# A change to a kernel

A Trainium2 kernel in raw Bass. Each change is traced through the code before it is run; then its result is given, and at the end why.

## The inputs

From the reference program:

~~~python
kernel_name = 'mk_gnn_resnorm_d2_gnn_r8_1fa59f'
~~~

The reference program's inputs, by name, type and shape:

~~~text
x: float32 [6250, 128]
src: int32 [100000]
dst: int32 [100000]
edge_attr_128: float32 [100000, 128]
edge_weight: float32 [100000]
L0_gnn_W1: float32 [128, 128]
L0_gnn_b1: float32 [128]
L0_gnn_W2: float32 [128, 128]
L0_gnn_b2: float32 [128]
L1_gnn_fc_w: float32 [128, 128]
L1_gnn_fc_r_w: float32 [128, 128]
L1_gnn_attn_w: float32 [1, 384]
L1_gnn_loop_w: float32 [128, 128]
~~~

## The kernel

This version passes the check below. Parts that the changes do not touch are left out, as marked.

~~~python
import concourse.bass as bass
from concourse import mybir
from contextlib import ExitStack
FP32 = mybir.dt.float32
BF16 = mybir.dt.bfloat16
I32 = mybir.dt.int32
ALU = mybir.AluOpType
ACT = mybir.ActivationFunctionType
AX = mybir.AxisListType
N, E, D = 6250, 100000, 128
P = 128
W = 128
GT = 8
T = -(-E // P)
G = -(-T // GT)
TC = G * GT
EB = -(-T // P)
FT = E // P
FR = E - FT * P
NB = -(-N // P)
NP = NB * P
NLAST = N - (NB - 1) * P
XW = D + 4
BW = 512
NK = -(-NP // BW)
MARGIN = (W - GT) // 2
R = 21
R0 = 20
NS = 4
NR = 4
ND = 16
NJ = 6
CH = [4] * 23 + [2, 2, 2]
HALO = 3 * P
DOFF = 2 * P
DLEN = DOFF + TC * P + 2 * P
FAR = float(1 << 20)
BIG = 1.0e30
EPS = 1.0e-5
SLOPE = 0.01
assert sum(CH) == G and TC - T < GT
def base(t):
    return min(max(GT * t - MARGIN, 0), NP - W)
def tiles(q):
    return range(q * GT, min((q + 1) * GT, T))
def pieces(t):
    b, out = base(t), []
    for k in range(b // BW, (b + W - 1) // BW + 1):
        lo, hi = max(b, k * BW), min(b + W, (k + 1) * BW)
        out.append((k, lo - k * BW, hi - k * BW, lo - b))
    return out
def blocks(k):
    return range(k * BW // P, min((k + 1) * BW // P, NB))
FIRST = [min(t for t in range(T) if any(p[0] == k for p in pieces(t))) for k in range(NK)]
LAST = [max(t for t in range(T) if any(p[0] == k for p in pieces(t))) for k in range(NK)]
CLOSE = [t // GT for t in LAST]
TURN = [q - 3 for q in CLOSE]
CHUNK = [sum(CH[:c]) for c in range(len(CH) + 1)]
STARTS = {CHUNK[c]: c for c in range(1, len(CH))}
NF = 8
assert all(CHUNK[c + NF] - CHUNK[c] >= R for c in range(len(CH) - NF))
def chunk_of(q):
    return next(c for c in range(len(CH)) if q < CHUNK[c + 1])
def turned_with(q):
    c = chunk_of(q)
    return c + 1 if q + 1 == CHUNK[c + 1] and c + 1 < len(CH) else c
def build(nc, x, src, dst, edge_attr, edge_weight, W1, b1, W2, b2, fc_w, fc_r_w, attn_w, loop_w, out):
    ctx = ExitStack()
    with ctx:
        def sb(name, shape, dt=FP32):
            return ctx.enter_context(nc.sbuf_tensor(name, shape, dt))
        def sem(name):
            return ctx.enter_context(nc.semaphore(name))
        def scratch(name, shape, dt=FP32):
            return nc.dram_tensor(name, shape, dt).ap()
        x1_d = scratch("x1_d", (NP, D))
        h1_d = scratch("h1_d", (NP, D))
        x2_d = scratch("x2_d", (NP, XW))
        lo_d = scratch("lo_d", (2 * P * P,), BF16)
        dpad_d = scratch("dpad_d", (DLEN,), I32)
        iota_i = sb("iota_i", [P, P], I32)
        pidx_i = sb("pidx_i", [P, 1], I32)
        iota = sb("iota", [P, P])
        iota_h = sb("iota_h", [P, P], BF16)
        pidx = sb("pidx", [P, 1])
        ident = sb("ident", [P, P])
        ones = sb("ones", [P, P])
        zero_h = sb("zero_h", [P, BW], BF16)
        epsc = sb("epsc", [P, 1])
        flag = sb("flag", [1, 1], I32)
        odd = sb("odd", [P, 4])
        ring = sb("ring", [P, R, GT, XW])
        rows = sb("rows", [P, NB, XW])
        SR = sb("SR", [P, NS + NR, GT, W])
        S, rh = SR[:, 0:NS], SR[:, NS:NS + NR]
        SH = SR[:, :, :, :].rearrange("p s t w -> p (s t w)").bitcast(BF16).rearrange("p (s t w) -> p s t w", s=ND, t=GT)
        srcC = sb("srcC", [P, TC], I32)
        rankC = sb("rankC", [P, TC])
        ewC = sb("ewC", [P, TC])
# ... lines 100 to 105 left out
        U = sb("U", [P, 4700])
# ... lines 107 to 140 left out
        b1B = sb("b1B", [P, D])
        b2B = sb("b2B", [P, D])
        bst = sb("bst", [P, 5, 6])
        mv = sb("mv", [P, 5, 2])
        sd = sb("sd", [P, 5])
        rs = sb("rs", [P, 5])
        setup = ring[:, R - 7:R].rearrange("p s t d -> p (s t d)")
        lanes = [setup[:, k * EB * P:(k + 1) * EB * P].rearrange("p (b t) -> p b t", t=P) for k in range(5)]
        srcR, dstR = lanes[0].bitcast(I32), lanes[1].bitcast(I32)
        ewR, srcF, dstF = lanes[2:5]
        baseT = setup[:, 5 * EB * P:5 * EB * P + TC]
        baseI = setup[:, 5 * EB * P + TC:5 * EB * P + 2 * TC].bitcast(I32)
        tmpC = setup[:, 5 * EB * P + 2 * TC:5 * EB * P + 3 * TC]
        loI = baseI[:, 0:2 * P].rearrange("p (b t) -> p b t", b=2)
        raw = ring[:, R - 8].rearrange("p t d -> p (t d)")
        fcw, fcrw, lw, a0B, a1B, a2B = (raw[:, k * D:(k + 1) * D] for k in range(6))
        aw3 = raw[0:3, 6 * D:7 * D]
        padI = ring[0:1, R - 9].rearrange("p t d -> p (t d)").bitcast(I32)
        flat = ring[:, :, :, :].rearrange("p s t d -> p (s t d)")
        wideA, wideB, wideC = (flat[:, k * NP:(k + 1) * NP] for k in range(3))
        wideD = rows[:, :, :].rearrange("p b d -> p (b d)")[:, 0:NP]
        wring = ring[:, 18]
        dstC, fC = cols[:, 0:TC], cols[:, TC:2 * TC]
        baseWi, baseW = U[:, 0:TC].bitcast(I32), U[:, TC:2 * TC]
        dcol, wcol, Wm = U[:, 1600:1600 + GT], U[:, 1608:1608 + GT], U[:, 1616:1617]
        stageW = U[:, 1624:1624 + GT].bitcast(I32)
        wred, wdiag, wden = U[:, 1664:1664 + P], U[:, 1792:1792 + 2 * P], U[:, 2048:2048 + NB]
        wtmp = U[:, 2112:2112 + 3 * NB].rearrange("p (k b) -> p k b", k=3)
        wx, wpre, wout, wxT = U[:, 2304:2304 + XW], Lb[:, 0, 0:D], Lb[:, 1, 0:D], Lb[:, 2, 0:D]
        ps = [ctx.enter_context(nc.psum_tensor(f"ps{k}", [P, BW], FP32)) for k in range(8)]
        sems = {}
        def s(name):
            if name not in sems:
                sems[name] = sem(name)
            return sems[name]
        gathered = [sem(f"gathered{j}") for j in range(R)]
        rh_loaded = [sem(f"rh_loaded{j}") for j in range(NR)]
        xres_loaded = [sem(f"xres_loaded{j}") for j in range(2)]
        lo_loaded = [sem(f"lo_loaded{j}") for j in range(2)]
        drows_loaded = [sem(f"drows_loaded{j}") for j in range(2)]
        first_landed = [sem(f"first_landed{j}") for j in range(NF)]
        block = ctx.enter_context(nc.Block())
        def landed(gg):
            return sum(16 * (len(tiles(g % G)) - (g >= 2 * G and g - 2 * G in STARTS)) for g in range(gg % R, gg + 1, R))
        def first_turns(c):
            return 16 * len(range(c, 0, -NF))
        def rh_turns(d):
            return 16 * (d // NR + 1) + 16 * sum(1 for e in range(d + 1) if e % G == G - 1 and e % NR == d % NR)
        def closed(p, k):
            return p * G + CLOSE[k] + 1
        def any_wide(eng):
            eng.wait_ge(s("flag_made"), 1)
            return eng.If(eng.value_load(flag[0:1, 0:1], min_val=0, max_val=1) != 0)
        def ecols(g):
            return bass.ds(g * GT, GT)
        @block.sync
        def _(sp):
            sp.wait_ge(s("pads_set"), 4)
            def load_rows(dram, tile, loaded, first):
                for b in range(first, EB - 1):
                    sp.dma_start(tile[:, b, :], dram[b * P * P:(b + 1) * P * P].rearrange("(t p) -> t p", p=P)).then_inc(loaded, 16)
                last = FT - (EB - 1) * P
                sp.dma_start(tile[0:last, EB - 1, :], dram[(EB - 1) * P * P:FT * P].rearrange("(t p) -> t p", p=P)).then_inc(loaded, 16)
                sp.dma_start(tile[last:last + 1, EB - 1, 0:FR], dram[FT * P:E].rearrange("(a n) -> a n", a=1)).then_inc(loaded, 16)
            sp.dma_start(srcR[:, 0, :], src[0:P * P].rearrange("(t p) -> t p", p=P)).then_inc(s("src0_loaded"), 16)
            load_rows(dst, dstR, s("dst_loaded"), 0)
            load_rows(edge_weight, ewR, s("ew_loaded"), 0)
            load_rows(src, srcR, s("src_loaded"), 1)
            for dram, tile in ((W1, w1), (W2, w2), (fc_w, fcw), (fc_r_w, fcrw), (loop_w, lw)):
                sp.dma_start(tile[:, :], dram[:, :]).then_inc(s("weights_loaded"), 16)
            sp.dma_start(aw3, attn_w.rearrange("a (k d) -> (a k) d", k=3)).then_inc(s("weights_loaded"), 16)
            for dram, tile in ((b1, b1B), (b2, b2B)):
                sp.dma_start(tile[:, :], dram.rearrange("(a d) -> a d", a=1).broadcast_to([P, D])).then_inc(s("weights_loaded"), 16)
            for b in range(0, NB - 1, 8):
                sp.dma_start(rows[:, b:b + 8, 0:D], x[b * P:(b + 8) * P, :].rearrange("(b p) d -> p b d", p=P)).then_inc(s("x_loaded"), 16)
            sp.dma_start(rows[0:NLAST, NB - 1, 0:D], x[(NB - 1) * P:N, :]).then_inc(s("x_loaded"), 16)
            sp.wait_ge(s("lo_made"), 1)
            sp.dma_start(lo_d.rearrange("(b t p) -> t b p", t=P, p=P), loH[:, :, :]).then_inc(s("lo_stored"), 16)
            sp.dma_start(dpad_d[DOFF:DOFF + E].rearrange("(p j) -> p j", p=125), dst.rearrange("(p j) -> p j", p=125)).then_inc(s("dpad_stored"), 16)
            sp.wait_ge(s("constants_set"), 1)
            sp.dma_start(dpad_d[0:DOFF].rearrange("(a n) -> a n", a=1), padI[:, 0:DOFF]).then_inc(s("dpad_stored"), 16)
            sp.dma_start(dpad_d[DOFF + E:DLEN].rearrange("(a n) -> a n", a=1), padI[:, DOFF:DOFF + DLEN - DOFF - E]).then_inc(s("dpad_stored"), 16)
            def load_rh(q, slot):
                n = min(GT, FT - q * GT)
                if n < GT:
                    sp.dma_start(rh[0:FR, slot, n, :], edge_attr[FT * P:E, :]).then_inc(rh_loaded[slot], 16)
                sp.dma_start(rh[:, slot, 0:n, :], edge_attr[q * GT * P:(q * GT + n) * P, :].rearrange("(t p) d -> p t d", p=P)
                             ).then_inc(rh_loaded[slot], 16)
            def load_lo(q):
                sp.dma_start(loB[:, q % 2, :], lo_d[q * GT * P:(q + 1) * GT * P].rearrange("(a n) -> a n", a=1).broadcast_to([P, GT * P])
                             ).then_inc(lo_loaded[q % 2], 16)
# ... lines 232 to 247 left out
            def load_xres(k):
                if k >= 2:
                    sp.wait_ge(s("residual_added"), k - 1)
                b0, b1_ = blocks(k)[0], blocks(k)[-1] + 1
                if b1_ * P <= N:
                    sp.dma_start(xres[:, k % 2, 0:b1_ - b0, :], x[b0 * P:b1_ * P, :].rearrange("(b p) d -> p b d", p=P)).then_inc(xres_loaded[k % 2], 16)
                else:
                    sp.dma_start(xres[0:NLAST, k % 2, 0, :], x[b0 * P:N, :]).then_inc(xres_loaded[k % 2], 16)
            load_xres(0)
# ... lines 257 to 263 left out
            def load_drows(c):
                t0, n = CHUNK[c] * GT, min(CHUNK[c + 1] * GT, T) - CHUNK[c] * GT
                first = DOFF + (t0 - 1) * P - 1
                sp.dma_start(dR[0:n, c % 2, :], bass.AP(dpad_d.tensor, first, [[P, n], [1, 386]])).then_inc(drows_loaded[c % 2], 16)
            sp.wait_ge(s("picked"), T)
            sp.wait_ge(s("rh_dotted"), G)
            load_drows(0)
            load_drows(1)
            for d in range(NR):
                load_rh(d, (G + d) % NR)
            for c in range(len(CH)):
                if c + 2 < len(CH):
                    sp.wait_ge(s("penned"), c + 1)
                    load_drows(c + 2)
                for q in range(CHUNK[c], CHUNK[c + 1]):
                    if q + NR < G:
                        sp.wait_ge(s("summed"), 2 * G + q + 1)
                        load_rh(q + NR, (G + q + NR) % NR)
            sp.wait_ge(s("out_stored"), 16 * NK)
            with any_wide(sp):
# ... lines 284 to 286 left out
                sp.wait_ge(s("wide_x1"), 1)
                sp.dma_start(x1_d.rearrange("(b p) d -> p b d", p=P), rows[:, :, 0:D]).then_inc(s("wide_x1_stored"), 16)
                sp.wait_ge(s("wide_h1"), NB)
                sp.dma_start(h1_d.rearrange("(b p) d -> p b d", p=P), rows[:, :, 0:D]).then_inc(s("wide_h1_stored"), 16)
                for b in range(NB):
                    if b:
                        sp.wait_ge(s("wide_res"), b)
                    sp.dma_start(wx[0:min(P, N - b * P), 0:D], x[b * P:min(N, (b + 1) * P), :]).then_inc(s("wide_xr"), 16)
                sp.wait_ge(s("wide_x2"), NB)
                sp.dma_start(x2_d.rearrange("(b p) d -> p b d", p=P), rows[:, :, :]).then_inc(s("wide_x2_stored"), 16)
                with sp.Fori(0, G - 1) as g:
                    sp.wait_ge(s("wide_group"), g + (4 * G + 1))
                    sp.sem_inc(s("sp_passed"))
                    sp.dma_start(rh[:, 0], edge_attr[bass.ds(g * (GT * P), GT * P), :].rearrange("(t p) d -> p t d", p=P)).then_inc(s("wide_rh"), 16)
                sp.wait_ge(s("wide_group"), 5 * G)
                n = FT - (G - 1) * GT
                sp.dma_start(rh[0:FR, 0, n, :], edge_attr[FT * P:E, :]).then_inc(s("wide_tail"), 16)
                sp.wait_ge(s("wide_tail"), 16)
                sp.dma_start(rh[:, 0, 0:n, :], edge_attr[(G - 1) * GT * P:FT * P, :].rearrange("(t p) d -> p t d", p=P)).then_inc(s("wide_rh"), 16)
                for b in range(NB):
                    if b:
                        sp.wait_ge(s("wide_pre"), b)
                    sp.dma_start(wx, x2_d[b * P:(b + 1) * P, :]).then_inc(s("wide_xr"), 16)
                    sp.wait_ge(s("wide_out"), b + 1)
                    sp.dma_start(out[b * P:min(N, (b + 1) * P), :], wout[0:min(P, N - b * P), :]).then_inc(s("wide_stored"), 16)
                sp.wait_ge(s("wide_stored"), 16 * NB)
        @block.gpsimd
        def _(pool):
            nc.gpsimd.memset(srcR[:, EB - 1, :], 0).then_inc(s("pads_set"), 1)
            nc.gpsimd.memset(dstR[:, EB - 1, :], int(FAR)).then_inc(s("pads_set"), 1)
            nc.gpsimd.memset(ewR[:, EB - 1, :], 0.0).then_inc(s("pads_set"), 1)
            nc.gpsimd.iota(iota_i[:, :], [[1, P]], base=0, channel_multiplier=0).then_inc(s("iota_made"), 1)
            nc.gpsimd.iota(pidx_i[:, :], [[1, 1]], base=0, channel_multiplier=1).then_inc(s("iota_made"), 1)
            nc.gpsimd.memset(rows[:, NB - 1, 0:D], 0.0).then_inc(s("pads_set"), 1)
            nc.gpsimd.iota(baseI, [[GT, TC]], base=-MARGIN, channel_multiplier=0).then_inc(s("iota_made"), 1)
            def gathers(p, table, width):
                for q in range(G):
                    gg = p * G + q
                    if p == 0 and q == R0:
                        pool.wait_ge(s("x1_stored"), 16 * 7)
                    if p == 0 and q == R - 9:
                        pool.wait_ge(s("setup_done"), 1)
                        pool.wait_ge(s("dpad_stored"), 48)
                    if gg >= R:
                        pool.wait_ge(s("summed"), gg - R + 1)
                    for k, t in enumerate(tiles(q)):
                        landing = first_landed[STARTS[q] % NF] if p == 2 and k == 0 and q in STARTS else gathered[gg % R]
                        pool.indirect_dma_start(ring[:, gg % R, k, 0:width], None, (x if p == 0 and q < R0 else table)[:, :],
                                                bass.IndirectOffsetOnAxis(ap=srcC[:, t:t + 1], axis=0)).then_inc(landing, 16)
                    if p == 0 and q == P // GT - 1:
                        pool.wait_ge(s("cols_copied"), 7)
            pool.wait_ge(s("cols_copied"), 1)
            gathers(0, x1_d, D)
            pool.wait_ge(s("h1_stored"), 16 * NK)
            gathers(1, h1_d, D)
            pool.wait_ge(s("x2_stored"), 16 * NK)
            gathers(2, x2_d, XW)
            def wide_gathers(n, phase, table, width, stored):
                pool.wait_ge(stored, 16)
                with pool.Fori(0, G) as g:
                    pool.wait_ge(s("wide_group"), g + (phase * G + 1))
                    pool.sem_inc(s("pool_passed"))
                    nc.gpsimd.tensor_copy(stageW, srcC[:, ecols(g)]).then_inc(s("wide_staged"), 1)
                    pool.wait_ge(s("wide_staged"), g + (n * G + 1))
                    pool.sem_inc(s("pool_passed"))
                    for k in range(GT):
                        pool.indirect_dma_start(wring[:, k, 0:width], None, table[:, :],
                                                bass.IndirectOffsetOnAxis(ap=stageW[:, k:k + 1], axis=0)).then_inc(s("wide_gathered"), 16)
            with any_wide(pool):
                pool.wait_ge(s("out_stored"), 16 * NK)
                nc.gpsimd.iota(baseWi, [[GT, TC]], base=-MARGIN, channel_multiplier=0).then_inc(s("wide_iota"), 1)
                wide_gathers(0, 1, x1_d, D, s("wide_x1_stored"))
                wide_gathers(1, 2, h1_d, D, s("wide_h1_stored"))
                wide_gathers(2, 3, x2_d, XW, s("wide_x2_stored"))
                wide_gathers(3, 4, x2_d, D, s("wide_x2_stored"))
        @block.tensor
        def _(pe):
            pe.wait_ge(s("ident_made"), 1)
            turns = [0]
            def rows_to_cols(tile, first, n):
                i = turns[0]
                turns[0] += 1
                if i >= 4:
                    pe.wait_ge(s("cols_copied"), i - 3)
                for b in range(n):
                    last = nc.tensor.transpose(ps[i % 4][:, b * P:(b + 1) * P], tile[:, first + b, :], ident[:, :])
                last.then_inc(s("cols_ready"), 1)
# ... lines 374 to 394 left out
            def clear(bank, m):
                nc.tensor.matmul(bank, zero_h[0:1, 0:m], zero_h[0:1, :], start=True, stop=False)
            def deg_cols(k):
                pe.wait_ge(s("deg_evac"), k + 1)
                for j, b in enumerate(blocks(k)):
                    last = nc.tensor.matmul(ps[5][:, b:b + 1], deg3[:, k % 2, j * P:(j + 1) * P], ones[0:3, 0:1], start=True, stop=True)
                last.then_inc(s("deg_cols"), 1)
            for q in range(G):
                pe.wait_ge(s("deg_onehot"), q + 1)
                for j, t in enumerate(tiles(q)):
                    for k, lo, hi, w0 in pieces(t):
                        if t == FIRST[k]:
                            if k >= 2:
                                pe.wait_ge(s("deg_evac"), k - 1)
                            clear(ps[6 + k % 2][0:3, :], 3)
                        last = nc.tensor.matmul(ps[6 + k % 2][0:3, lo:hi], ewP[:, t, :], SH[:, q % ND, j, w0:w0 + hi - lo],
                                                start=False, stop=t == LAST[k])
                last.then_inc(s("deg_summed"), 1)
                for k in range(NK):
                    if CLOSE[k] == q - 1:
                        deg_cols(k)
            deg_cols(NK - 1)
            def lookup(q):
                pe.wait_ge(s("lo_onehot"), q + 1)
                if q >= 2:
                    pe.wait_ge(s("prod_made"), q - 1)
                for j in range(GT):
                    for part in range(3):
                        last = nc.tensor.matmul(ps[3 + q % 2][:, 64 * j:64 * j + NB], ohL[:, q % 2, j * P:(j + 1) * P], tab[:, part, :],
                                                start=part == 0, stop=part == 2)
                last.then_inc(s("looked_up"), 1)
            def open_bank(p, k):
                if p * NK + k >= 2:
                    pe.wait_ge(s("evacd"), p * NK + k - 1)
                acc = ps[(p * NK + k) % 2]
                clear(acc[:, :], P)
                if p == 2:
                    clear(ps[2 + k % 2][:, :], P)
                    return
                if p == 1:
                    pe.wait_ge(s("h1_made"), k + 1)
                for j, b in enumerate(blocks(k)):
                    nc.tensor.matmul(acc[:, j * P:(j + 1) * P], rows[:, b, 0:D], ident[:, :], start=False, stop=False)
            def sum_group(p, q):
                gg = p * G + q
                pe.wait_ge(gathered[gg % R], landed(gg))
                if p == 2:
                    if q in STARTS:
                        pe.wait_ge(first_landed[STARTS[q] % NF], first_turns(STARTS[q]))
                    pe.wait_ge(rh_loaded[(G + q) % NR], rh_turns(G + q))
                pe.wait_ge(s("S_built"), gg + 1)
                for j, t in enumerate(tiles(q)):
                    for k, lo, hi, w0 in pieces(t):
                        if t == FIRST[k]:
                            open_bank(p, k)
                        last = nc.tensor.matmul(ps[(p * NK + k) % 2][:, lo:hi], ring[:, gg % R, j, 0:D], S[:, gg % NS, j, w0:w0 + hi - lo],
                                                start=False, stop=t == LAST[k])
                        if p == 2:
                            last = nc.tensor.matmul(ps[2 + k % 2][:, lo:hi], rh[:, (G + q) % NR, j, :], S[:, gg % NS, j, w0:w0 + hi - lo],
                                                    start=False, stop=t == LAST[k])
                last.then_inc(s("summed"), 1)
            def layer(p, k, weight):
                gb = p * NK + k
                pe.wait_ge(s("evacd"), gb + 1)
                if gb:
                    pe.wait_ge(s("l_free"), gb)
                for j, b in enumerate(blocks(k)):
                    last = nc.tensor.matmul(ps[2][:, j * P:(j + 1) * P], aggT[:, gb % 2, j * P:(j + 1) * P], weight[:, :], start=True, stop=True)
                last.then_inc(s("l_prod"), 1)
            def s1_rows(k):
                pe.wait_ge(s("diag_made"), k + 1)
                if k:
                    pe.wait_ge(s("s1B_made"), k)
                for j, b in enumerate(blocks(k)):
                    last = nc.tensor.matmul(ps[3][:, j * P:(j + 1) * P], ones[:, :], diag[:, j, :], start=True, stop=True)
                last.then_inc(s("s1_spread"), 1)
            pe.wait_ge(s("tab_split"), 1)
            pe.wait_ge(s("x1_made"), 7)
            pe.wait_ge(s("x1_made_act"), 7)
            lookup(0)
            for q in range(G):
                if q + 1 < R0:
                    lookup(q + 1)
                sum_group(0, q)
# ... lines 479 to 496 left out
            def turn_e(c):
                t0, n = CHUNK[c] * GT, min(CHUNK[c + 1] * GT, T) - CHUNK[c] * GT
                pe.wait_ge(s("e_made"), c + 1)
                if c:
                    pe.wait_ge(s("shifted"), c)
                for h in range(3):
                    last = nc.tensor.transpose(ps[4][0:n, h * P:(h + 1) * P], eC[:, t0 + h:t0 + h + n], ident[:, :])
                last.then_inc(s("e_turned"), 1)
            def turn_alpha(c):
                t0, n = CHUNK[c] * GT, min(CHUNK[c + 1] * GT, T) - CHUNK[c] * GT
                pe.wait_ge(s("alpha_rows"), c + 1)
                nc.tensor.transpose(ps[5][:, 0:n], alR[0:n, :], ident[0:n, 0:n]).then_inc(s("alpha_turned"), 1)
            def turn_x(k):
                if k:
                    pe.wait_ge(s("xT_evac"), k)
                for j, b in enumerate(blocks(k)):
                    last = nc.tensor.transpose(ps[7][:, j * P:(j + 1) * P], rows[:, b, 0:D], ident[:, :])
                last.then_inc(s("xT_made"), 1)
            def fin(k):
                return ps[6][:, 0:len(blocks(k)) * P] if k + 1 < NK else ps[7][:, 2 * P:3 * P]
            def begin_out(k):
                pe.wait_ge(s("xT_evac"), k + 1)
                if 0 < k < NK - 1:
                    pe.wait_ge(s("fin_free"), k)
                xT = x2T if k + 1 < NK else tail[:, 0]
                nc.tensor.matmul(fin(k), zero_h[0:1, 0:P], zero_h[0:1, 0:len(blocks(k)) * P], start=True, stop=False)
                for j, b in enumerate(blocks(k)):
                    blk = slice(j * P, (j + 1) * P)
                    nc.tensor.matmul(fin(k)[:, blk], xT[:, blk], wz[:, :], start=False, stop=False)
            def end_out(k):
                pe.wait_ge(s("evacd"), 2 * NK + k + 1)
                ax, ar = (aggx, aggr) if k + 1 < NK else (tail[:, 1], tail[:, 2])
                for j, b in enumerate(blocks(k)):
                    blk = slice(j * P, (j + 1) * P)
                    nc.tensor.matmul(fin(k)[:, blk], ax[:, blk], fcwT[:, :], start=False, stop=False)
                    last = nc.tensor.matmul(fin(k)[:, blk], ar[:, blk], fcrwT[:, :], start=False, stop=j + 1 == len(blocks(k)))
                last.then_inc(s("fin_prod"), 1)
            pe.wait_ge(s("s1B_made"), NK)
            turn_e(0)
            turn_alpha(0)
            for c in range(len(CH)):
                for q in range(CHUNK[c], CHUNK[c + 1]):
                    if q + 1 == CHUNK[c + 1] and c + 1 < len(CH):
                        turn_e(c + 1)
                    sum_group(2, q)
                    for k in range(NK):
# ... lines 543 to 546 left out
                        if TURN[k] == q:
                            turn_x(k)
                if c + 1 < len(CH):
                    turn_alpha(c + 1)
            end_out(NK - 1)
            def wide_sums(ph, gathers_in, emit):
                with pe.Fori(0, G) as g:
                    if ph:
                        pe.wait_ge(s("wide_gathered"), g * (16 * GT) + 16 * GT * (gathers_in * G + 1))
                    if ph == 3:
                        pe.wait_ge(s("wide_rh"), g * 16 + 16)
                    pe.sem_inc(s("pe_passed"))
                    with pe.Fori(0, NB) as r:
                        pe.wait_ge(s("wide_S"), g * NB + r + (ph * G * NB + 1))
                        emit()
            def wide_node_sum(at):
                for k in range(GT):
                    last = nc.tensor.matmul(ps[2][:, at:at + 1], S[:, 0, k, :], ones[:, 0:1], start=k == 0, stop=k == GT - 1)
                return last
            def wide_row_sum(a, tile):
                for k in range(GT):
                    last = nc.tensor.matmul(ps[2][:, a * W:(a + 1) * W], tile[:, k, 0:D], S[:, 0, k, :], start=k == 0, stop=k == GT - 1)
                return last
            def wide_agg():
                wide_row_sum(0, wring)
                wide_row_sum(1, rh[:, 0])
                wide_node_sum(2 * W).then_inc(s("wide_summed"), 1)
            def wide_layer(l, weight):
                for b in range(NB):
                    blk = slice(b * P, (b + 1) * P)
                    pe.wait_ge(s("wide_u"), l * NB + b + 1)
                    nc.tensor.transpose(ps[0][:, 0:P], rows[:, b, 0:D], ident[:, :]).then_inc(s("wide_turned"), 1)
                    pe.wait_ge(s("wide_self"), l * NB + b + 1)
                    nc.tensor.matmul(ps[1][:, 0:D], wideA[:, blk], weight[:, :], start=True, stop=True).then_inc(s("wide_prod"), 1)
# ... lines 581 to 603 left out
        def _(act):
# ... lines 605 to 617 left out
            def evacuate(p, k):
# ... lines 619 to 621 left out
                if p == 2:
                    if 0 < k < NK - 1:
                        act.wait_ge(s("fin_prod"), k)
                    ax, ar = (aggx, aggr) if k + 1 < NK else (tail[:, 1], tail[:, 2])
                    nc.scalar.copy(ax[:, 0:n], ps[gb % 2][:, 0:n])
                    nc.scalar.copy(ar[:, 0:n], ps[2 + k % 2][:, 0:n]).then_inc(s("evacd"), 1)
                    return
                if gb >= 2:
                    act.wait_ge(s("l_prod"), gb - 1)
# ... lines 631 to 641 left out
            def spread_s1(k):
                n = len(blocks(k))
                act.wait_ge(s("s1_spread"), k + 1)
                if k >= 2:
                    act.wait_ge(s("picked"), sum(1 for t in range(T) if (base(t) + W - 1) // BW < k - 1))
                if k:
                    act.wait_ge(s("s1B_made"), k)
                    nc.scalar.copy(s1B[:, k % 2, 0:P], s1B[:, 1 - k % 2, BW:BW + P])
                nc.scalar.copy(s1B[:, k % 2, P:P + n * P], ps[3][:, 0:n * P]).then_inc(s("s1B_made"), 1)
# ... lines 651 to 660 left out
            def copy_x(k):
                n = len(blocks(k))
                act.wait_ge(s("xT_made"), k + 1)
                if 0 < k < NK - 1:
                    act.wait_ge(s("fin_prod"), k)
                if k + 1 < NK:
                    nc.scalar.copy(x2T[:, 0:n * P], ps[7][:, 0:n * P]).then_inc(s("xT_evac"), 1)
                else:
                    nc.scalar.copy(tail[:, 0], ps[7][:, 0:P]).then_inc(s("xT_evac"), 1)
            def at(k):
                return slice(0, len(blocks(k))) if k + 1 < NK else slice(4, 5)
            def root(k):
                act.wait_ge(s("stats_made"), NK + k + 1)
                nc.scalar.activation(sd[:, at(k)], mv[:, at(k), 1], ACT.Sqrt, bias=epsc[:, 0:1]).then_inc(s("std_made"), 1)
            def store(k):
                n = len(blocks(k))
                act.wait_ge(s("out_made"), k + 1)
                b0, b1_ = blocks(k)[0], blocks(k)[-1] + 1
                if b1_ * P <= N:
                    o = outT[:, 0:n * P].rearrange("p (b d) -> p b d", d=D)
                    act.dma_start(out[b0 * P:b1_ * P, :].rearrange("(b p) d -> p b d", p=P), o).then_inc(s("out_stored"), 16)
                else:
                    act.dma_start(out[b0 * P:N, :], tail[0:NLAST, 3]).then_inc(s("out_stored"), 16)
            def exponent(c):
                n = min(CHUNK[c + 1] * GT, T) - CHUNK[c] * GT
                act.wait_ge(s("shifted"), c + 1)
                nc.scalar.activation(ex[0:n, :], ex[0:n, :], ACT.Exp).then_inc(s("e_exp"), 1)
            for c in range(len(CH)):
                exponent(c)
                for k in range(NK - 2):
                    if chunk_of(CLOSE[k] + 6) == c:
                        root(k)
                        store(k)
                if c + 1 == len(CH):
                    nc.scalar.activation(sd[:, 4:5], epsc[:, 0:1], ACT.Sqrt)
                for q in range(G):
                    for k in range(NK):
                        if turned_with(q) == c and TURN[k] == q:
                            copy_x(k)
                        if turned_with(q) == c and CLOSE[k] == q:
                            evacuate(2, k)
            root(NK - 2)
# ... lines 703 to 725 left out
        def _(dve):
            v = nc.vector
            steps = [0]
            def link(ins):
                steps[0] += 1
                ins.then_inc(s("dve_step"), 1)
                dve.wait_ge(s("dve_step"), steps[0])
# ... lines 733 to 742 left out
            def cols_from(first, n):
                ncol[0] += 1
                dve.wait_ge(s("cols_ready"), ncol[0])
                return slice(first * P, min((first + n) * P, TC)), ps[(ncol[0] - 1) % 4][:, 0:min(n * P, TC - first * P)]
            at, got = cols_from(0, 1)
            v.tensor_copy(srcC[:, at], got).then_inc(s("cols_copied"), 1)
            dve.wait_ge(s("dst_loaded"), 16 * (EB + 1))
            v.tensor_copy(dstF, dstR).then_inc(s("dstF_made"), 1)
# ... lines 751 to 764 left out
            for first, n in ((1, 4), (5, EB - 5)):
                at, got = cols_from(first, n)
                v.tensor_copy(srcC[:, at], got).then_inc(s("cols_copied"), 1)
            v.memset(zero_h[:, :], 0.0)
            v.memset(ones[:, :], 1.0)
# ... lines 770 to 776 left out
            dve.wait_ge(s("cols_copied"), 7)
            link(v.tensor_scalar(hiI, srcC[:, 0:R0 * GT], 7, None, ALU.arith_shift_right))
            link(v.tensor_copy(hiC, hiI))
            def weights():
# ... lines 781 to 792 left out
            def find_odd():
                link(v.tensor_tensor(tmpC, rankC[:, :], baseT, ALU.add))
                link(v.tensor_tensor(dstF.rearrange("p b t -> p (b t)")[:, 0:T - 1], tmpC[:, 0:T - 1], tmpC[:, 1:T], ALU.is_equal))
                link(v.tensor_reduce(odd[:, 0:1], dstF.rearrange("p b t -> p (b t)")[:, 0:T - 1], AX.X, ALU.max))
                link(v.tensor_scalar(tmpC, rankC[:, :], 0.0, None, ALU.is_lt))
                link(v.tensor_reduce(odd[:, 1:2], tmpC[:, 0:T], AX.X, ALU.max))
                link(v.tensor_scalar(tmpC, rankC[:, :], float(W), None, ALU.is_ge))
                link(v.scalar_tensor_tensor(tmpC, rankC[:, :], FAR / 2, tmpC, ALU.is_lt, ALU.mult))
                link(v.tensor_reduce(odd[:, 2:3], tmpC[:, 0:T], AX.X, ALU.max))
                v.tensor_reduce(odd[:, 3:4], odd[:, 0:3], AX.X, ALU.max).then_inc(s("odd_found"), 1)
                dve.wait_ge(s("odd_found"), 1)
                dve.sem_inc(s("setup_done"), 1)
            def set_flag():
                dve.wait_ge(s("odd_turned"), 1)
                link(v.tensor_reduce(odd[0:1, 0:1], ps[4][0:1, 0:P], AX.X, ALU.max))
                v.tensor_copy(flag[:, :], odd[0:1, 0:1]).then_inc(s("flag_made"), 1)
            for q in range(G):
                if q >= ND:
                    dve.wait_ge(s("deg_summed"), q - ND + 1)
                for j, t in enumerate(tiles(q)):
                    last = v.tensor_scalar(SH[:, q % ND, j, :], iota_h[:, :], rankC[:, t:t + 1], None, ALU.is_equal)
                last.then_inc(s("deg_onehot"), 1)
# ... lines 815 to 836 left out
            def build_S(p, q, w):
                gg = p * G + q
                if gg >= NS:
                    dve.wait_ge(s("summed"), gg - NS + 1)
                for j, t in enumerate(tiles(q)):
                    last = v.tensor_scalar(S[:, gg % NS, j, :], iota[:, :], rankC[:, t:t + 1], w[:, t:t + 1], ALU.is_equal, ALU.mult)
                last.then_inc(s("S_built"), 1)
            def lo_onehot(q):
                dve.wait_ge(lo_loaded[q % 2], 16 * (q // 2 + 1))
                if q >= 2:
                    dve.wait_ge(s("looked_up"), q - 1)
                v.tensor_scalar(ohL[:, q % 2, :], loB[:, q % 2, :], pidx[:, 0:1], None, ALU.is_equal).then_inc(s("lo_onehot"), 1)
            def select(q):
                at = slice(q * GT, (q + 1) * GT)
                link(v.tensor_tensor(maskH, iota[:, 0:NB].unsqueeze(1).broadcast_to([P, GT, NB]),
                                     hiC[:, at].unsqueeze(2).broadcast_to([P, GT, NB]), ALU.is_equal))
                dve.wait_ge(s("looked_up"), q + 1)
                v.tensor_tensor(prod, ps[3 + q % 2][:, :].rearrange("p (t a) -> p t a", t=GT)[:, :, 0:NB], maskH, ALU.mult
                                ).then_inc(s("prod_made"), 1)
                dve.wait_ge(s("prod_made"), q + 1)
                link(v.tensor_reduce(wraw[:, at], prod, AX.X, ALU.add))
                v.tensor_tensor(wraw[:, at], wraw[:, at], ewC[:, at], ALU.mult).then_inc(s("selected"), 1)
                dve.wait_ge(s("selected"), q + 1)
            def rh_dot(d):
                dve.wait_ge(rh_loaded[d % NR], rh_turns(d))
                for j, t in enumerate(tiles(d)):
                    last = v.scalar_tensor_tensor(rh[:, d % NR, j, :], rh[:, d % NR, j, :], 1.0, v2B[:, :], ALU.mult, ALU.mult,
                                                  accum_out=s2C[:, t:t + 1])
                last.then_inc(s("rh_dotted"), 1)
            def hidden(k):
                dve.wait_ge(s("l_prod"), k + 1)
                if k >= 2:
                    dve.wait_ge(s("h1_made"), k - 1)
                for j, b in enumerate(blocks(k)):
                    last = v.scalar_tensor_tensor(u[:, k % 2, j * P:(j + 1) * P], ps[2][:, j * P:(j + 1) * P], dinv[:, b:b + 1], b1B[:, :],
                                                  ALU.mult, ALU.add)
                last.then_inc(s("l_free"), 1)
            lo_onehot(0)
            done = 0
            for q in range(G):
                if q < R0:
                    if q + 1 < R0:
                        lo_onehot(q + 1)
                    select(q)
                build_S(0, q, wraw if q < R0 else ewC)
                if q == R0 + 5:
                    set_flag()
# ... lines 884 to 927 left out
                last.then_inc(s("diag_made"), 1)
            def pick(t):
                k = (base(t) + W - 1) // BW
                at = P + base(t) - k * BW
                dve.wait_ge(s("s1B_made"), k + 1)
                if t >= NJ:
                    dve.wait_ge(s("picked"), t - NJ + 1)
                v.scalar_tensor_tensor(junk[:, t % NJ, :], iota[:, :], rankC[:, t:t + 1], s1B[:, k % 2, at:at + W], ALU.is_equal, ALU.mult,
                                       accum_out=s1C[:, t:t + 1]).then_inc(s("picked"), 1)
            dve.wait_ge(s("h1_stored"), 16 * NK)
            done = 0
            for q in range(G):
                build_S(1, q, ewC)
                for k in range(NK):
                    if CLOSE[k] == q - 2:
                        hidden2(k)
                    if CLOSE[k] == q - 3:
                        normal(k)
                end = sum(1 for t in range(T) for k in ((base(t) + W - 1) // BW,) if k + 1 < NK and CLOSE[k + 1] <= q - 5)
                for t in range(done, min(end, done + 10)):
                    pick(t)
                done = max(done, min(end, done + 10))
            for k in range(NK):
                if CLOSE[k] > G - 3:
                    hidden2(k)
                if CLOSE[k] > G - 4:
                    normal(k)
            for t in range(done, T):
                pick(t)
            dve.wait_ge(s("picked"), T)
            v.memset(eC[:, 0:1], 0.0)
            v.memset(eC[:, T + 1:TC + 2], 0.0)
            link(v.tensor_tensor(s1C[:, 0:T], s1C[:, 0:T], s2C[:, 0:T], ALU.add))
            lanes2 = ring[:, :, :, :].rearrange("p s t d -> p (s t) d")
            def scores(c):
                for q in range(CHUNK[c], CHUNK[c + 1]):
                    dve.wait_ge(gathered[(2 * G + q) % R], landed(2 * G + q))
                if c + 1 < len(CH):
                    dve.wait_ge(first_landed[(c + 1) % NF], first_turns(c + 1))
                a, b = CHUNK[c] * GT + (c > 0), min(CHUNK[c + 1] * GT + 1, T)
                at = a
                while at < b:
                    place = (2 * G + at // GT) % R * GT + at % GT
                    n = min(b - at, R * GT - place)
                    last = v.tensor_tensor(eC[:, 1 + at:1 + at + n], lanes2[:, place:place + n, D], s1C[:, at:at + n], ALU.add)
                    at += n
                link(last)
                v.scalar_tensor_tensor(eC[:, 1 + a:1 + b], eC[:, 1 + a:1 + b], SLOPE, eC[:, 1 + a:1 + b], ALU.mult, ALU.max
                                       ).then_inc(s("e_made"), 1)
            def segments(c):
                n = min(CHUNK[c + 1] * GT, T) - CHUNK[c] * GT
                dve.wait_ge(drows_loaded[c % 2], 16 * (c // 2 + 1))
                v.tensor_tensor(same[0:n, :], dR[0:n, c % 2, 1:386], dR[0:n, c % 2, 0:385], ALU.is_equal).then_inc(s("penned"), 1)
                dve.wait_ge(s("penned"), c + 1)
                link(v.tensor_scalar(pen[0:n, :], same[0:n, :], -1.0, BIG, ALU.add, ALU.mult))
            def maxima(c):
                n = min(CHUNK[c + 1] * GT, T) - CHUNK[c] * GT
                e = ps[4][0:n, 0:HALO]
                dve.wait_ge(s("e_turned"), c + 1)
                link(v.tensor_tensor_scan(mx[0:n, :], pen[0:n, 0:HALO], e, -BIG, ALU.add, ALU.max))
                link(v.tensor_tensor_scan(mxr[0:n, ::-1], pen[0:n, 1:HALO + 1][:, ::-1], mx[0:n, ::-1], -BIG, ALU.add, ALU.max))
                v.tensor_tensor(ex[0:n, :], e, mxr[0:n, :], ALU.subtract).then_inc(s("shifted"), 1)
            def alphas(c):
                n = min(CHUNK[c + 1] * GT, T) - CHUNK[c] * GT
                dve.wait_ge(s("e_exp"), c + 1)
                link(v.tensor_tensor_scan(den[0:n, :], same[0:n, 0:HALO], ex[0:n, :], 0.0, ALU.mult, ALU.add))
                link(v.tensor_tensor_scan(denr[0:n, ::-1], pen[0:n, 1:HALO + 1][:, ::-1], den[0:n, ::-1], -BIG, ALU.add, ALU.max))
                link(v.reciprocal(denr[0:n, P:2 * P], denr[0:n, P:2 * P]))
                v.tensor_tensor(alR[0:n, :], ex[0:n, P:2 * P], denr[0:n, P:2 * P], ALU.mult).then_inc(s("alpha_rows"), 1)
            def alpha_cols(c):
                t0, n = CHUNK[c] * GT, min(CHUNK[c + 1] * GT, T) - CHUNK[c] * GT
                dve.wait_ge(s("alpha_turned"), c + 1)
                link(v.tensor_copy(alC[:, t0:t0 + n], ps[5][:, 0:n]))
            def at(k):
                return slice(0, len(blocks(k))) if k + 1 < NK else slice(4, 5)
            def summed_up(k):
                n = len(blocks(k))
                return (pre2[:, 0:n * P] if k + 1 < NK else tail[:, 4]).rearrange("p (b d) -> p b d", d=D)
            def statistics(k):
                n = len(blocks(k))
                b0 = blocks(k)[0]
                dve.wait_ge(s("fin_prod"), k + 1)
                got = ps[6][:, 0:n * P] if k + 1 < NK else ps[7][:, 2 * P:3 * P]
                o = summed_up(k)
                v.scalar_tensor_tensor(o, got.rearrange("p (b d) -> p b d", d=D), 0.0, rows[:, b0:b0 + n, 0:D], ALU.max, ALU.add
# ... lines 1013 to 1020 left out
            def normalise(k):
                n = len(blocks(k))
                o = summed_up(k)
                dve.wait_ge(s("std_made"), NK + k + 1)
                link(v.reciprocal(rs[:, at(k)], sd[:, at(k)]))
                made = outT if k + 1 < NK else tail[:, 3]
                if 0 < k < NK - 1:
                    dve.wait_ge(s("out_stored"), 16 * k)
                for j in range(n):
                    i = at(k).start + j
                    last = v.tensor_scalar(made[:, j * P:(j + 1) * P], o[:, j, :], mv[:, i, 0:1], rs[:, i:i + 1], ALU.subtract, ALU.mult)
                last.then_inc(s("out_made"), 1)
            for c in range(len(CH)):
                scores(c)
                segments(c)
                maxima(c)
                alphas(c)
                alpha_cols(c)
                for q in range(CHUNK[c], CHUNK[c + 1]):
                    build_S(2, q, alC)
                    for k in range(NK - 2):
# ... lines 1042 to 1049 left out
            def across(col):
                return col.unsqueeze(2).broadcast_to([P, GT, W])
            def wide_group(g, phase):
                dve.wait_ge(s("wide_added"), g * NB + (phase * G * NB + 1))
                dve.sem_inc(s("dve_passed"))
                v.tensor_copy(dcol, dstC[:, ecols(g)]).then_inc(s("wide_group"), 1)
                dve.wait_ge(s("wide_group"), g + (phase * G + 1))
                dve.sem_inc(s("dve_passed"))
# ... lines 1058 to 1073 left out
            def wide_add(target, got):
                return v.tensor_tensor(target, target, got, ALU.add)
            def wide_layer(l, bias):
                for b in range(NB):
# ... lines 1078 to 1080 left out
                    dve.wait_ge(s("wide_prod"), l * NB + b + 1)
                    if l == 0 and b:
                        dve.wait_ge(s("wide_h1"), b)
                    v.scalar_tensor_tensor(wpre, ps[1][:, 0:D], dinv[:, b:b + 1], bias, ALU.mult, ALU.add).then_inc(s("wide_u"), 1)
# ... lines 1085 to 1089 left out
            def wide_stats(n):
                link(v.bn_stats(bst[:, 0, :], wpre))
                v.bn_aggr(mv[:, 0, :], bst[:, 0, :]).then_inc(s("wide_stats"), 1)
                dve.wait_ge(s("wide_std"), n + 2)
                link(v.reciprocal(rs[:, 0:1], sd[:, 0:1]))
            def wide_normal(b, res, ready, dest):
                dve.wait_ge(ready, b + 1)
                dve.wait_ge(s("wide_xr"), 16 * (b + 1))
                v.tensor_tensor(wpre, wpre, res, ALU.add).then_inc(s("wide_res"), 1)
                dve.wait_ge(s("wide_res"), b + 1)
                wide_stats(b)
                link(v.tensor_scalar(dest, wpre, mv[:, 0, 0:1], rs[:, 0:1], ALU.subtract, ALU.mult))
            with any_wide(dve):
# ... lines 1103 to 1108 left out
                dve.sem_inc(s("wide_added"), 1)
                wide_sums(0, 0, lambda r: wide_add(dinv[:, bass.ds(r, 1)], ps[2][:, 0:1]))
                dve.wait_ge(s("wide_added"), G * NB + 1)
                link(v.tensor_scalar(dinv[:, :], dinv[:, :], 1.0, None, ALU.add))
# ... lines 1113 to 1121 left out
                link(v.memset(wideA, 0.0))
                wide_sums(1, 1, lambda r: wide_add(wideA[:, bass.ds(r * P, P)], ps[2][:, 0:W]))
                dve.wait_ge(s("wide_x1_stored"), 16)
                dve.sem_inc(s("wide_u"), 1)
                wide_layer(0, b1B[:, :])
                dve.wait_ge(s("wide_h1_stored"), 16)
                link(v.memset(wideA, 0.0))
                wide_sums(2, 2, lambda r: wide_add(wideA[:, bass.ds(r * P, P)], ps[2][:, 0:W]))
                wide_layer(1, b2B[:, :])
                link(v.memset(wideA, -BIG))
                z = S[:, 1]
                with dve.Fori(0, G) as g:
# ... lines 1134 to 1140 left out
                    with dve.Fori(0, NB) as r:
# ... lines 1142 to 1149 left out
                        dve.sem_inc(s("dve_passed"))
                        v.tensor_tensor(wideA[:, bass.ds(r * P, P)], wideA[:, bass.ds(r * P, P)], wred, ALU.max)
                        v.tensor_scalar(dcol, dcol, float(P), None, ALU.subtract).then_inc(s("wide_added"), 1)
                        dve.wait_ge(s("wide_added"), g * NB + r + (3 * G * NB + 2))
# ... lines 1154 to 1171 left out
                with dve.Fori(0, G) as g:
# ... lines 1173 to 1176 left out
                    with dve.Fori(0, NB) as r:
                        s1row, mrow = (a[:, bass.ds(r * P, P)].unsqueeze(1).broadcast_to([P, GT, W]) for a in (wideC, wideD))
                        step = g * (5 * NB) + r * 5
                        v.tensor_tensor(z, s1row, across(wcol), ALU.add).then_inc(s("wide_soft"), 1)
# ... lines 1181 to 1195 left out
                        dve.sem_inc(s("dve_passed"))
                        wide_add(wideA[:, bass.ds(r * P, P)], ps[2][:, 0:W])
                        wide_add(wideB[:, bass.ds(r * P, P)], ps[2][:, W:2 * W])
                        wide_add(wden[:, bass.ds(r, 1)], ps[2][:, 2 * W:2 * W + 1]).then_inc(s("wide_soft"), 1)
                        dve.wait_ge(s("wide_soft"), step + 5)
                        dve.sem_inc(s("dve_passed"))
# ... lines 1202 to 1220 left out
_INS = ['x', 'src', 'dst', 'edge_attr_128', 'edge_weight', 'L0_gnn_W1', 'L0_gnn_b1', 'L0_gnn_W2', 'L0_gnn_b2', 'L1_gnn_fc_w', 'L1_gnn_fc_r_w', 'L1_gnn_attn_w', 'L1_gnn_loop_w']
_OUTS = [((6250, 128), 'float32')]
def kernel(**inputs):
# ... lines 1224 to 1229 left out
    for name in _INS:
        a = _np.ascontiguousarray(inputs[name])
        arrays[f"in_{name}_dram"] = a
        args.append(nc.dram_tensor(f"in_{name}_dram", a.shape, _mybir.dt.from_np(a.dtype), kind="ExternalInput").ap())
    for i, (shape, dtype) in enumerate(_OUTS):
        dt = _mybir.dt.from_np(_np.dtype(dtype))
        args.append(nc.dram_tensor(f"out_{i}_dram", shape, dt, kind="ExternalOutput").ap())
    build(nc, *args)
    r = _run(nc, [arrays], core_ids=[0])
    got = tuple(r.results[0][f"out_{i}_dram"] for i in range(len(_OUTS)))
    return got[0]
~~~

## The check

Each version is built for the chip and then run in the instruction-level simulator with its race detector on. The run must end, and the outputs must be finite and agree with the reference within bounds. A version can fail by a data race, a semaphore race, a deadlock, NaN or inf, wrong values, a read of memory that it has not written, or a refusal by the build. The simulator fills memory that was never written with NaN and refuses most reads of bytes that still belong to an earlier tile.

## Change 1, to the kernel above

~~~diff
--- before.py
+++ after.py
@@ -58,6 +58,7 @@
 CHUNK = [sum(CH[:c]) for c in range(len(CH) + 1)]
 STARTS = {CHUNK[c]: c for c in range(1, len(CH))}
 NF = 8
+PACE = 3
 assert all(CHUNK[c + NF] - CHUNK[c] >= R for c in range(len(CH) - NF))
 def chunk_of(q):
     return next(c for c in range(len(CH)) if q < CHUNK[c + 1])
@@ -319,6 +320,7 @@
             nc.gpsimd.iota(pidx_i[:, :], [[1, 1]], base=0, channel_multiplier=1).then_inc(s("iota_made"), 1)
             nc.gpsimd.memset(rows[:, NB - 1, 0:D], 0.0).then_inc(s("pads_set"), 1)
             nc.gpsimd.iota(baseI, [[GT, TC]], base=-MARGIN, channel_multiplier=0).then_inc(s("iota_made"), 1)
+            sent = []
             def gathers(p, table, width):
                 for q in range(G):
                     gg = p * G + q
@@ -331,6 +333,11 @@
                         pool.wait_ge(s("summed"), gg - R + 1)
                     for k, t in enumerate(tiles(q)):
                         landing = first_landed[STARTS[q] % NF] if p == 2 and k == 0 and q in STARTS else gathered[gg % R]
+                        earlier = [g for g in sent[-PACE:-PACE + 1] if g[0] // G == p]
+                        for g, j in earlier:
+                            if not (p == 2 and j == 0 and g - 2 * G in STARTS):
+                                pool.wait_ge(gathered[g % R], landed(g) - 16 * (len(tiles(g % G)) - 1 - j))
+                        sent.append((gg, k))
                         pool.indirect_dma_start(ring[:, gg % R, k, 0:width], None, (x if p == 0 and q < R0 else table)[:, :],
                                                 bass.IndirectOffsetOnAxis(ap=srcC[:, t:t + 1], axis=0)).then_inc(landing, 16)
                     if p == 0 and q == P // GT - 1:
~~~

### Trace

1. The hunks in order.
 - Hunk 1 adds the constant `PACE = 3`.
 - Hunk 2 adds the Python list `sent`, shared by the three calls of `gathers`.
 - Hunk 3 adds, before each `indirect_dma_start` on the Pool queue, up to one wait on `gathered[g % R]`, where `g` is the group of an earlier gather, and appends `(gg, k)` to `sent`. No buffer, bank, shape or operand changes.

2. Hunk 1: is the name `PACE` already taken? No printed line uses it, and its only readers are the slice bounds of hunk 3. It closes there.

3. Hunk 2: which entry does `sent[-PACE:-PACE + 1]` take? It is `sent[-3:-2]`, read before the current gather is appended.
 - With 0, 1 or 2 entries the slice is empty.
 - With 3 entries it is the first.
 - So gather i looks at gather i-3, and two younger ones, i-2 and i-1, have already been issued.
 - The filter `g[0] // G == p` drops entries of the previous pass. `sent` holds all gathers in issue order, so the index stays right.

4. Hunk 3, the wait value. T = 782, G = 98, R = 21; groups 0 to 96 have 8 tiles and group 97 has 6.
 - First trips, p = 0, q = 0: k = 0, 1, 2 do not wait. At k = 3 the entry is (0, 0), with `landed(0)` = 128 and value 128 - 16*7 = 16. At k = 4 it is 32.
 - At q = 1, k = 0 the entry is (0, 5), value 96; at k = 2 it is (0, 7), value 128.
 - A middle trip is gg = 21, k = 3: the entry is (21, 0) and `landed(21)` = 256, so the value is 144. The older 128 are all in, because `pool.wait_ge(s("summed"), gg - R + 1)` follows PE's `pe.wait_ge(gathered[gg % R], landed(gg))`.
 - Last group, k = 5: the entry is j = 2, value `landed` - 16*(6-1-2), that is three tiles of this group.

5. Do groups that begin a chunk in pass 2 break the count? There `landed` counts one tile fewer, since tile 0 posts on `first_landed`. For j = 3 of an 8-tile group the value is older + 112 - 64 = older + 48, which is tiles 1 to 3. For j = 0 the `if not (p == 2 and j == 0 and g - 2 * G in STARTS)` skips the wait. The totals agree.

6. Can the new wait block for ever? Each value counts only increments of gathers issued earlier on Pool, the one waited for included. Those DMAs need nothing further from Pool, so the value is always reached. The `summed` waits remain as they were, and PE needs only gathers that Pool has already passed. No cycle appears.

7. Does only the intended gather meet the wait? Take p = 0, q = 0, k = 3. The waiter asks `gathered[0]` for 16, meant for tile 0. Tiles 1 and 2 are already in flight, and both end with `.then_inc(landing, 16)` where `landing` is the same `gathered[0]`. The Trainium skill's DMA page (DMA: Bandwidth & Descriptors) states that nothing orders DMAs across the 16 engines, and that with two DMAs in flight on one semaphore a wait for a multiple of 16 can pass before the intended one has landed, filled by the later one's early completions. So 16 may be tile 1's increment, or a mix of all three.

8. Does a line order tile 0 before tiles 1 and 2? They are issued at k = 1 and k = 2 with no wait of their own, because `earlier` is empty. At k = 4 the value 32 is asked with tiles 1, 2 and 3 possibly open. The same holds at gg = 21, k = 3: 144 can come from tile 1 or 2. Only j = 7 (j = 5 in the last group) asks for the full total, where no other increment is open. Nearly every new wait is therefore ambiguous.

9. Do the old waits share this? PE's wait is for `landed(gg)`, a full total, and the next round's gathers on that slot are held by `summed`. `scores` needs a single first tile ahead of its group and uses the separate `first_landed` for it. The partial counts on `gathered` are new.

10. Does it spoil data? PE still waits for the totals before reading `ring`, and slot reuse still waits for `summed`. An early pass of a pacing wait only weakens the pacing, so values and memory order stay intact.

11. Weighing: no deadlock, operand or data fault appears. The one fault is certain from the first group on: a wait for 16 on `gathered[0]` that increments of three unordered gathers can meet. The forecast is a semaphore race reported at the fourth gather; what could contradict it is a checker that takes gathers on one queue as completing in order.

Verdict before the run: it fails with a semaphore race (chance of passing: 17 in 100).

### Result

The version failed with a semaphore race.

~~~text
SemaphoreRace: Pool (I-1011) waits for semaphore $100 gathered0 >= 16, which can be met by Pool (I-1002) (incremented it to 16) and also by Pool (I-1008) (incremented it to 48): on hardware the wait may pass after either.
~~~

## Trying a fix

Step 7 found this: Pool's wait for `gathered0` >= 16 is the one at k = 3, met by I-1002 or by I-1008, which reached 48. The repair must count every gather already issued on that semaphore; waiting at every third gather for `sent[-1:]` keeps the limit.

~~~diff
--- before.py
+++ after.py
@@ -334,5 +334,5 @@
                     for k, t in enumerate(tiles(q)):
                         landing = first_landed[STARTS[q] % NF] if p == 2 and k == 0 and q in STARTS else gathered[gg % R]
-                        earlier = [g for g in sent[-PACE:-PACE + 1] if g[0] // G == p]
+                        earlier = [g for g in sent[-1:] if k % PACE == 0 and g[0] // G == p]
                         for g, j in earlier:
                             if not (p == 2 and j == 0 and g - 2 * G in STARTS):
~~~

Waits now stand at k = 0, 3 and 6 and ask for everything issued on the semaphore: 48, 96, then 128 in group 0. Later increments follow each wait on Pool, so none can meet it early. In chunk-opening groups k = 3 asks for older + 32, since tile 0 posts on `first_landed`. The risk is a miscounted total or a hidden second fault; the counts match `landed`, so passing is likely. Chance of passing: 91 in 100.

The patched version passed the check.

The run confirms that the patch cures the race: each pacing wait counts every gather issued so far on its semaphore. The patched version was not run on a chip. It gives up the sliding window, since each wait drains that semaphore. "every third gather" is loose: after k = 6 comes k = 0, two gathers on. "must count every gather already issued" is too strict: semaphores that no two open gathers share would also cure the race.

## Why change 1 failed

The rule is in the message, and the Trainium skill's DMA page agrees: two DMAs in flight on one semaphore can fill each other's count. Before the change, each printed wait on `gathered` asked for a full total, and `summed` held back the slot's next gathers.

On a chip the wait could pass early, but it guards only pacing: PE and `scores` read `ring` behind full totals. By the printed code results would be unharmed (not run).

The trace in hindsight. The forecast was right, and step 7 decided it. Step 8 has one false detail, "Only j = 7 (j = 5 in the last group) asks for the full total": no wait for j = 5 of the last group exists. At k = 5 that group looks back to j = 2, and the next pass drops its j = 3 to 5 through `g[0] // G == p`, the filter that step 3 had described. Step 1 is too wide in "before each `indirect_dma_start` on the Pool queue": the one in `wide_gathers` gets no new wait, which does not touch the forecast. The result settles the doubt left in step 11: the checker does not take gathers on one queue as completing in order.

To carry over. When a change adds a wait for a partial count on a DMA semaphore, look at the DMAs that may be open on it at that moment; if one that the wait does not count was issued with no wait for those that it counts, the count does not say which has landed; a semaphore that no other open DMA increments cures that, and so does a wait for the total of all issued on it so far.
